# A change to a kernel

A Trainium2 kernel in Tile for eight cores. Each change is traced through the code before it is run; then its result is given, and at the end why.

## The inputs

From the reference program:

~~~python
kernel_name = 'mk_recurrent_d1_jaxref_r8_c8ed87'
~~~

The reference program's inputs, by name, type and shape, before any split over the cores:

~~~text
L0_attn_x: bfloat16 [1, 1024, 512]
L0_attn_wq: bfloat16 [512, 512]
L0_attn_bq: bfloat16 [512]
L0_attn_wk: bfloat16 [512, 128]
L0_attn_bk: bfloat16 [128]
L0_attn_wv: bfloat16 [512, 128]
L0_attn_bv: bfloat16 [128]
L0_ffn_W: bfloat16 [512, 512]
L0_ffn_b: bfloat16 [512]
L0_ffn_A: bfloat16 [8, 512, 16]
L0_ffn_B: bfloat16 [8, 16, 512]
L0_ffn_p_scores: bfloat16 [8]
~~~

## The kernel

This version passes the check below.

~~~python
import contextlib
import numpy as np
import concourse.bass as bass
from concourse import mybir
from concourse.replica_groups import get_cc_xor_peer_info
F32, BF, FH = mybir.dt.float32, mybir.dt.bfloat16, mybir.dt.float16
ALU = mybir.AluOpType
ACTF = mybir.ActivationFunctionType
ET = mybir.EngineType
SHIFT = 45.0
def input_shard_spec():
    return {}
def rope_tables():
    inv = 1.0 / 10000.0 ** (np.arange(0, 16, 2, dtype=np.float32) / 16)
    ang = np.arange(1024, dtype=np.float32)[None, :] * inv[:, None]
    c8, s8 = np.cos(ang), np.sin(ang)
    cs = np.concatenate([c8, c8, -s8, s8]).astype(np.float16)
    return np.tile(cs, (4, 2)), np.ascontiguousarray(cs.T)
def kernel(tc, ins, outs):
    nc = tc.nc
    ins = {k: v[tuple([slice(None)] * len(v.shape))] for k, v in ins.items()}
    x = ins["L0_attn_x"][0]
    out = outs[0][0]
    wq, bq, wk, bk, wv, bv = (ins["L0_attn_" + n] for n in ("wq", "bq", "wk", "bk", "wv", "bv"))
    W, b, A, Bm, ps = (ins["L0_ffn_" + n] for n in ("W", "b", "A", "B", "p_scores"))
    ktab_np, qtab_np = rope_tables()
    ktab_d = nc.inline_tensor(ktab_np, name="ktab")
    qtab_d = nc.inline_tensor(qtab_np, name="qtab")
    id_d = nc.inline_tensor(np.eye(128, dtype=np.float16), name="idh")
    id32_d = nc.inline_tensor(np.eye(128, dtype=np.float32), name="idf")
    with contextlib.ExitStack() as es:
        cst = es.enter_context(tc.sbuf_pool(name="cst", bufs=1))
        wrk = es.enter_context(tc.sbuf_pool(name="wrk", bufs=3))
        pp = es.enter_context(tc.sbuf_pool(name="pp", bufs=5))
        psS = es.enter_context(tc.psum_pool(name="psS", bufs=2))
        psA = es.enter_context(tc.psum_pool(name="psA", bufs=1))
        psW = es.enter_context(tc.psum_pool(name="psW", bufs=2))
        es.enter_context(tc.manual_schedule(engines={ET.PE, ET.Activation, ET.DVE, ET.Pool, ET.SP}))
        def sb(shape, dt, name):
            return cst.tile(shape, dt, name=name)
        xs = [sb([128, 512], BF, f"x{j}") for j in range(8)]
        ktab = sb([128, 1024], FH, "ktab_s")
        qtab = sb([128, 32], FH, "qtab_s")
        idh = sb([128, 128], FH, "idh_s")
        idf = sb([128, 128], F32, "idf_s")
        wk_r = sb([128, 4, 128], BF, "wk_r")
        wv_r = sb([128, 4, 128], BF, "wv_r")
        wq_r = sb([128, 4, 512], BF, "wq_r")
        bqb = sb([1, 2, 512], BF, "bqb")
        bkr = sb([1, 128], BF, "bkr")
        bvb = sb([128, 128], BF, "bvb")
        W_r = sb([128, 4, 512], BF, "W_r")
        A_r = sb([128, 4, 8, 16], BF, "A_r")
        B_r = sb([128, 512], BF, "B_r")
        p_c = sb([128, 1], BF, "p_c")
        wq_v = wq.rearrange("(c p) n -> p c n", p=128)
        def arms():
            for arm in tc.SwitchCoreId([ET.SP], n=128):
                rank = arm.logical % 8
                def lx(j):
                    g = (rank + j) % 8
                    nc.sync.dma_start(out=xs[j][:], in_=x[g * 128:(g + 1) * 128, :])
                yield rank * 128, lx
        nc.scalar.preload_act_table_set("natural_log_exp_and_others")
        for o, lx in arms():
            lx(0)
            lx(1)
        nc.scalar.dma_start(out=idh[:], in_=id_d[:, :])
        nc.scalar.dma_start(out=wk_r[:], in_=wk.rearrange("(c p) n -> p c n", p=128))
        for o, lx in arms():
            nc.sync.dma_start(out=qtab[:], in_=qtab_d[o:o + 128, :])
            nc.sync.dma_start(out=ktab[:, 0:128], in_=ktab_d[:, o:o + 128])
        nc.scalar.dma_start(out=wq_r[:, :, 0:256], in_=wq_v[:, :, 0:256])
        nc.scalar.dma_start(out=wq_r[:, :, 256:512], in_=wq_v[:, :, 256:512])
        tc.no_sync_barrier()
        nc.sync.dma_start(out=wv_r[:], in_=wv.rearrange("(c p) n -> p c n", p=128))
        for o, lx in arms():
            nc.sync.dma_start(out=ktab[:, 128:1024], in_=ktab_d[:, o + 128:o + 1024])
            for j in range(2, 8):
                lx(j)
        warm = sb([128, 512], BF, "warm")
        nc.gpsimd.memset(warm[:], 0.0)
        ones = sb([1, 128], FH, "ones")
        nc.gpsimd.memset(ones[:], 1.0)
        nc.gpsimd.dma_start(out=bqb[:, 0], in_=bq.unsqueeze(0))
        nc.gpsimd.dma_start(out=bkr[:], in_=bk.unsqueeze(0))
        vaug = sb([128, 8, 8, 32], BF, "vaug")
        nc.gpsimd.memset(vaug[:, :, :, 16:32], 0.0)
        nc.gpsimd.memset(vaug[:, :, :, 16:17], 1.0)
        bkx = sb([1, 2, 4, 2, 16], BF, "bkx")
        dst, src = bkx[:].rearrange("p f j u d -> p (f j) u d"), bkr[:].rearrange("p (g d) -> p g d", d=16)
        nc.gpsimd.tensor_copy(out=dst[:, :, 0, :], in_=src)
        for h in range(2):
            nc.gpsimd.tensor_copy(out=dst[:, :, 1, h * 8:h * 8 + 8], in_=src[:, :, 8 - h * 8:16 - h * 8])
        nc.gpsimd.dma_start(out=bqb[:, 1], in_=b.unsqueeze(0))
        for c in range(4):
            nc.gpsimd.dma_start(out=A_r[:, c], in_=A[:, c * 128:(c + 1) * 128, :].rearrange("e p r -> p e r"))
        nc.gpsimd.dma_start(out=B_r[:], in_=Bm.rearrange("e r o -> (e r) o"))
        nc.gpsimd.dma_start(out=p_c[:], in_=ps.unsqueeze(1).broadcast_to([8, 16]).unsqueeze(2))
        nc.gpsimd.dma_start(out=idf[:], in_=id32_d[:, :])
        nc.gpsimd.dma_start(out=bvb[:], in_=bv.unsqueeze(0).broadcast_to([128, 128]))
        nc.gpsimd.dma_start(out=W_r[:], in_=W.rearrange("(c p) n -> p c n", p=128))
        wps = psW.tile([128, 512], F32, name="wps", tag="w")
        for i in range(9):
            nc.tensor.matmul(wps[:], lhsT=warm[:, 0:128], rhs=warm[:], start=True, stop=True)
        wkx = sb([128, 4, 2, 4, 2, 16], BF, "wkx")
        def expand(eng, dst, src):
            eng(out=dst[:, :, 0, :], in_=src)
            for h in range(2):
                eng(out=dst[:, :, 1, h * 8:h * 8 + 8], in_=src[:, :, 8 - h * 8:16 - h * 8])
        def act_copy(out, in_):
            nc.scalar.activation(out=out, in_=in_, func=ACTF.Copy)
        khat = sb([128, 2, 1024], FH, "khat")
        xnT = [sb([128, 4, 128], FH, f"xnT{j}") for j in range(8)]
        xn = [sb([128, 512], FH, f"xn{j}") for j in range(8)]
        mv = sb([128, 8, 2], F32, "mv")
        lv = sb([128, 8], F32, "lv")
        rs = sb([128, 8], F32, "rs")
        epsb = sb([128, 1], F32, "epsb")
        shb = sb([128, 1], F32, "shb")
        nc.vector.memset(epsb[:], 1e-5)
        nc.vector.memset(shb[:], -SHIFT)
        def stats(j):
            st = wrk.tile([128, 6], F32, name="st")
            nc.vector.bn_stats(out=st[:], in_=xs[j][:])
            nc.vector.bn_aggr(out=mv[:, j], in_=st[:])
        def rstd(a, z):
            nc.scalar.activation(out=lv[:, a:z], in_=mv[:, a:z, 1], func=ACTF.Ln, bias=epsb[:])
            nc.scalar.activation(out=rs[:, a:z], in_=lv[:, a:z], func=ACTF.Exp, scale=-0.5)
        def norm(j):
            (nc.vector if j < 1 else nc.gpsimd).tensor_scalar(out=xn[j][:], in0=xs[j][:], scalar1=mv[:, j, 0:1], scalar2=rs[:, j:j + 1],
                                    op0=ALU.subtract, op1=ALU.mult)
        def T(j, act=False):
            tp = psW.tile([128, 4, 128], FH, name="tp", tag="w")
            for c in range(4):
                nc.tensor.transpose(tp[:, c, :], xn[j][:, c * 128:(c + 1) * 128], idh[:])
            (act_copy if act else nc.vector.tensor_copy)(out=xnT[j][:], in_=tp[:])
        def Kmm(j, kp, halves=(0, 1)):
            for f in halves:
                for c in range(4):
                    nc.tensor.matmul(kp[:, f, :], lhsT=wkx[:, c, f].rearrange("p j u d -> p (j u d)"),
                                     rhs=xnT[j][:, c, :], start=c == 0, stop=c == 3)
        def Kev(j, kp, halves=(0, 1)):
            for f in halves:
                nc.vector.scalar_tensor_tensor(out=khat[:, f, j * 128:(j + 1) * 128], in0=kp[:, f], scalar=bkc[:, f:f + 1],
                                               in1=ktab[:, j * 128:(j + 1) * 128], op0=ALU.add, op1=ALU.mult)
        def K(j):
            kp = psW.tile([128, 2, 128], F32, name="kp", tag="w")
            Kmm(j, kp)
            Kev(j, kp)
        def V(j, act=False):
            vp = psW.tile([128, 128], F32, name="vp", tag="w")
            for c in range(4):
                nc.tensor.matmul(vp[:], lhsT=xnT[j][:, c, :], rhs=wv_r[:, c, :], start=c == 0, stop=c == 3)
            (act_copy if act else nc.vector.tensor_copy)(out=vaug[:, j, :, 0:16], in_=vp[:].rearrange("p (g d) -> p g d", d=16))
        qh = sb([128, 2, 4, 128], FH, "qh")
        qr = sb([128, 2, 4, 4, 2, 2, 8], FH, "qr")
        def qbias(f, qp):
            nc.tensor.matmul(qp[:, f * 256:(f + 1) * 256], lhsT=ones[:], rhs=bqb[:, 0, f * 256:(f + 1) * 256],
                             start=True, stop=False)
        def qmm(f, qp):
            for c in range(4):
                nc.tensor.matmul(qp[:, f * 256:(f + 1) * 256], lhsT=xnT[0][:, c, :], rhs=wq_r[:, c, f * 256:(f + 1) * 256],
                                 start=False, stop=c == 3)
        def qrope(f, qp):
            qv = qp[:, f * 256:(f + 1) * 256].rearrange("p (h d) -> p h d", d=16)
            t1 = wrk.tile([128, 4, 4, 16], FH, name="t1")
            t2 = wrk.tile([128, 4, 4, 16], FH, name="t2")
            cosb = qtab[:, 0:16].unsqueeze(1).broadcast_to([128, 16, 16])
            nc.vector.tensor_tensor(out=t1[:].rearrange("p j r d -> p (j r) d"), in0=qv, in1=cosb, op=ALU.mult)
            t2v = t2[:].rearrange("p j r d -> p (j r) d")
            for h in range(2):
                sinb = qtab[:, 16 + h * 8:24 + h * 8].unsqueeze(1).broadcast_to([128, 16, 8])
                nc.vector.tensor_tensor(out=t2v[:, :, h * 8:h * 8 + 8], in0=qv[:, :, 8 - h * 8:16 - h * 8], in1=sinb, op=ALU.mult)
            o = qr[:, f].rearrange("p r j u h e -> p r j u (h e)")
            for u in range(2):
                nc.vector.tensor_tensor(out=o[:, :, :, u], in0=t1[:].rearrange("p j r d -> p r j d"),
                                        in1=t2[:].rearrange("p j r d -> p r j d"), op=ALU.add)
        def qT(f, pool, tag):
            qt = pool.tile([128, 4, 128], FH, name=f"qt{f}", tag=tag)
            for r in range(4):
                nc.tensor.transpose(qt[:, r, :], qr[:, f, r].rearrange("p j u h e -> p (j u h e)"), idh[:])
            nc.vector.tensor_copy(out=qh[:, f], in_=qt[:])
        order = [(j, f) for j in range(6) for f in range(2)] + [(6, 0), (7, 0), (6, 1), (7, 1)]
        units = [(j, f, jj) for j, f in order for jj in range(2)]
        acc = {}
        Sb, Pb = {}, {}
        def QK(i):
            j, f, jj = units[i]
            S = Sb[i] = psS.tile([128, 2, 512], F32, name="S")
            for u in range(2):
                g = jj * 2 + u
                nc.tensor.matmul(S[:, u, :], lhsT=khat[32 * g:32 * g + 32, f, j * 128:(j + 1) * 128],
                                 rhs=qh[32 * g:32 * g + 32, f].rearrange("p r q -> p (r q)"),
                                 start=True, stop=True, tile_position=(32 * g, 0))
        def EXP(i):
            P = Pb[i] = pp.tile([128, 2, 512], BF, name="P")
            nc.scalar.activation(out=P[:], in_=Sb[i][:], func=ACTF.Exp, scale=0.25, bias=-SHIFT)
        seen = {}
        def PV(i):
            j, f, jj = units[i]
            if f not in acc:
                acc[f] = psA.tile([128, 4, 128], F32, name=f"acc{f}", tag=f"a{f}")
            for u in range(2):
                g = jj * 2 + u
                n = seen.get((f, g), 0)
                seen[(f, g)] = n + 1
                nc.tensor.matmul(acc[f][32 * g:32 * g + 32].rearrange("p r q -> p (r q)"),
                                 lhsT=vaug[:, j, f * 4 + g, :], rhs=Pb[i][:, u, :],
                                 start=n == 0, stop=n == 7, tile_position=(0, 32 * g))
        g_t = sb([128, 512], F32, "g_t")
        xg = sb([128, 512], F32, "xg")
        WT = sb([128, 4, 512], BF, "WT")
        z = sb([128, 512], F32, "z")
        m = sb([128, 512], F32, "m")
        uT = sb([128, 128], FH, "uT")
        idb = sb([128, 128], BF, "idb")
        def wT(c):
            wp = psW.tile([128, 512], BF, name="wp", tag="w")
            for o in range(4):
                nc.tensor.transpose(wp[:, o * 128:(o + 1) * 128], W_r[:, o, c * 128:(c + 1) * 128], idb[:])
            nc.vector.tensor_copy(out=WT[:, c, :], in_=wp[:])
        def ffz():
            zp = psW.tile([128, 512], F32, name="zp", tag="w")
            for c in range(4):
                nc.tensor.matmul(zp[:], lhsT=xnT[0][:, c, :], rhs=WT[:, c, :], start=c == 0, stop=False)
            nc.tensor.matmul(zp[:], lhsT=ones[:], rhs=bqb[:, 1], start=False, stop=True)
            nc.vector.tensor_copy(out=z[:], in_=zp[:])
        def ffu():
            up = psW.tile([128, 128], F32, name="up", tag="w")
            for c in range(4):
                nc.tensor.matmul(up[:], lhsT=A_r[:, c].rearrange("p e r -> p (e r)"), rhs=xnT[0][:, c, :],
                                 start=c == 0, stop=c == 3)
            nc.vector.tensor_scalar(out=uT[:], in0=up[:], scalar1=p_c[:], scalar2=None, op0=ALU.mult)
        def ffm():
            mp = psW.tile([128, 512], F32, name="mp", tag="w")
            nc.tensor.matmul(mp[:], lhsT=uT[:], rhs=B_r[:], start=True, stop=True)
            nc.vector.tensor_copy(out=m[:], in_=mp[:])
        fs = {}
        def ffn1():
            n2 = sb([128, 2], F32, "n2")
            junk = sb([128, 512], F32, "junk")
            nc.vector.scalar_tensor_tensor(out=junk[:], in0=z[:], scalar=1.0, in1=z[:], op0=ALU.mult, op1=ALU.mult,
                                           accum_out=n2[:, 0:1])
            nc.vector.scalar_tensor_tensor(out=junk[:], in0=m[:], scalar=1.0, in1=m[:], op0=ALU.mult, op1=ALU.mult,
                                           accum_out=n2[:, 1:2])
            nc.vector.tensor_scalar(out=n2[:], in0=n2[:], scalar1=1e-18, scalar2=None, op0=ALU.max)
            ln = sb([128, 2], F32, "ln")
            nr = sb([128, 2], F32, "nr")
            fs.update(n2=n2, ln=ln, nr=nr)
        def ffn2():
            nc.scalar.activation(out=fs["ln"][:], in_=fs["n2"][:], func=ACTF.Ln)
            nc.scalar.activation(out=fs["nr"][:], in_=fs["ln"][:], func=ACTF.Exp, scale=0.5)
        def ffn3():
            nr = fs["nr"]
            gm = sb([128, 1], F32, "gm")
            nc.vector.tensor_scalar(out=gm[:], in0=nr[:, 1:2], scalar1=1e-6, scalar2=None, op0=ALU.add)
            nc.vector.reciprocal(out=gm[:], in_=gm[:])
            nc.vector.scalar_tensor_tensor(out=gm[:], in0=gm[:], scalar=0.5, in1=nr[:, 0:1], op0=ALU.mult, op1=ALU.mult)
            nc.vector.tensor_scalar(out=gm[:], in0=gm[:], scalar1=1.0, scalar2=None, op0=ALU.min)
            h = fs["h"] = sb([128, 512], F32, "h")
            nc.vector.scalar_tensor_tensor(out=h[:], in0=m[:], scalar=gm[:], in1=z[:], op0=ALU.mult, op1=ALU.add)
        def ffn4():
            e = fs["e"] = sb([128, 512], F32, "e")
            nc.scalar.activation(out=e[:], in_=fs["h"][:], func=ACTF.Exp, scale=-1.0)
        def ffn5():
            e, h = fs["e"], fs["h"]
            nc.vector.tensor_scalar(out=e[:], in0=e[:], scalar1=1.0, scalar2=None, op0=ALU.add)
            for q in range(4):
                sl = slice(q * 128, (q + 1) * 128)
                nc.vector.reciprocal(out=e[:, sl], in_=e[:, sl])
            nc.vector.tensor_tensor(out=g_t[:], in0=h[:], in1=e[:], op=ALU.mult)
            gv = g_t[:].rearrange("p (g r d) -> p g r d", r=4, d=16)
            bb = bvb[:].rearrange("p (g d) -> p g d", d=16)
            xv = xg[:].rearrange("p (g r d) -> p g r d", r=4, d=16)
            for r in range(4):
                nc.gpsimd.tensor_tensor(out=xv[:, :, r], in0=gv[:, :, r], in1=bb, op=ALU.mult)
            nc.gpsimd.tensor_tensor(out=xg[:], in0=xg[:], in1=xs[0][:], op=ALU.add)
        ob = [sb([128, 256], BF, f"ob{f}") for f in range(2)]
        rcv = [sb([128, 7, 256], BF, f"rcv{f}") for f in range(2)]
        for f in range(2):
            nc.gpsimd.memset(rcv[f][:], 0.0)
        def fin(f):
            ac = sb([128, 4, 128], F32, f"ac{f}")
            nc.vector.tensor_copy(out=ac[:], in_=acc[f][:])
            Tt = psW.tile([128, 4, 4, 32], F32, name="T", tag="w")
            for r in range(4):
                nc.tensor.transpose(Tt[:, r].rearrange("q j e -> q (j e)"), ac[:, r, :], idf[:])
            rc = sb([128, 4, 4], F32, f"rc{f}")
            nc.vector.reciprocal(out=rc[:].unsqueeze(3), in_=Tt[:, :, :, 16:17])
            s = sb([128, 4, 4, 16], F32, f"s{f}")
            nc.vector.tensor_tensor(out=s[:], in0=Tt[:, :, :, 0:16].rearrange("q r j d -> q j r d"),
                                    in1=rc[:].rearrange("q r j -> q j r").unsqueeze(3).broadcast_to([128, 4, 4, 16]), op=ALU.mult)
            s2 = s[:].rearrange("q j r d -> q (j r d)")
            nc.vector.tensor_tensor(out=s2, in0=s2, in1=g_t[:, f * 256:(f + 1) * 256], op=ALU.mult)
            nc.vector.tensor_tensor(out=ob[f][:], in0=s2, in1=xg[:, f * 256:(f + 1) * 256], op=ALU.add)
        def gather(f, tcc):
            for arm in tc.SwitchCoreId([ET.Pool], n=128):
                rank = arm.logical % 8
                if rank == 0:
                    tcc.wait_entry_barrier(synchronizes=[rcv[f][:]])
                    n = 0
                    for r in range(1, 8):
                        n += get_cc_xor_peer_info(arm.logical - rank + r, r).peer_dma_mask.bit_count()
                    tcc.wait_inc(tcc.sems[f], n, acquire=[rcv[f][:]])
                else:
                    p = get_cc_xor_peer_info(arm.logical, rank)
                    tcc.remote_dma(rcv[f][:, rank - 1, :], ob[f][:], remote_sem=tcc.sems[f], pid=p.peer_pid,
                                   routing_id=p.peer_routing_id, dma_engine_mask=p.peer_dma_mask)
            nc.sync.dma_start(out=out[0:128, f * 256:(f + 1) * 256], in_=ob[f][:])
            nc.sync.dma_start(out=out[128:1024, f * 256:(f + 1) * 256].rearrange("(s p) c -> p s c", p=128),
                              in_=rcv[f][:])
        stats(0)
        rstd(0, 1)
        norm(0)
        expand(act_copy, wkx[:].rearrange("p c f j u d -> p (c f j) u d"), wk_r[:].rearrange("p c (g d) -> p (c g) d", d=16))
        T(0)
        stats(1)
        qp = psA.tile([128, 512], F32, name="qp", tag="a1")
        qbias(0, qp)
        qmm(0, qp)
        rstd(1, 2)
        norm(1)
        bkp = psA.tile([128, 2], F32, name="bkp", tag="a0")
        for f in range(2):
            nc.tensor.matmul(bkp[:, f:f + 1], lhsT=bkx[:, f].rearrange("p j u d -> p (j u d)"), rhs=ones[:, 0:1],
                             start=True, stop=True)
        bkc = sb([128, 2], F32, "bkc")
        act_copy(bkc[:], bkp[:])
        kp0 = psW.tile([128, 2, 128], F32, name="kp", tag="w")
        Kmm(0, kp0)
        qbias(1, qp)
        qmm(1, qp)
        qrope(0, qp)
        Kev(0, kp0, (0,))
        V(0, act=True)
        qT(0, psA, "a0")
        QK(0)
        QK(1)
        T(1, act=True)
        EXP(0)
        qrope(1, qp)
        Kev(0, kp0, (1,))
        EXP(1)
        qT(1, psW, "w")
        QK(2)
        QK(3)
        K(1)
        PV(0)
        PV(1)
        V(1)
        pieces = {}
        def at(i, *fns):
            pieces.setdefault(i, []).extend(fns)
        at(2, lambda: stats(2), lambda: rstd(2, 3), lambda: norm(2), lambda: T(2))
        at(4, lambda: K(2), lambda: stats(3), lambda: stats(4))
        at(5, lambda: rstd(3, 5), lambda: norm(3))
        at(6, lambda: V(2), lambda: T(3), lambda: norm(4), lambda: stats(5), lambda: stats(6))
        at(7, lambda: rstd(5, 7), lambda: norm(5), lambda: norm(6))
        at(8, lambda: K(3), lambda: stats(7))
        at(9, lambda: rstd(7, 8), lambda: norm(7))
        at(10, lambda: V(3), lambda: T(4), lambda: nc.vector.tensor_copy(out=idb[:], in_=idh[:]))
        at(11, lambda: wT(0))
        at(12, lambda: K(4))
        at(13, lambda: wT(1))
        at(14, lambda: V(4), lambda: T(5))
        at(15, lambda: wT(2))
        at(16, lambda: K(5))
        at(17, lambda: wT(3))
        at(18, lambda: V(5), lambda: T(6))
        at(19, lambda: ffu())
        at(20, lambda: K(6), lambda: T(7))
        at(21, lambda: ffz())
        at(22, lambda: K(7), lambda: V(6))
        at(23, lambda: ffm(), lambda: ffn1())
        at(24, lambda: V(7), ffn2, ffn3)
        at(25, ffn4, ffn5)
        with tc.collective(replica_groups=[list(range(8))], shared_outs=[r[:] for r in rcv], sems=2) as tcc:
            for i in range(2, 32):
                EXP(i)
                if i + 2 < 32:
                    QK(i + 2)
                if i % 2 == 1:
                    PV(i - 1)
                    PV(i)
                for fn in pieces.get(i, []):
                    fn()
                if i == 28:
                    fin(0)
                    gather(0, tcc)
            fin(1)
            gather(1, tcc)
~~~

## The check

Each version is built for the chip and then run in the instruction-level simulator with its race detector on. The run must end, and the outputs must be finite and agree with the reference within bounds. A version can fail by a data race, a semaphore race, a deadlock, NaN or inf, wrong values, a read of memory that it has not written, or a refusal by the build. The simulator fills memory that was never written with NaN and refuses most reads of bytes that still belong to an earlier tile. Tile gives a tile its slot at its first write; tiles of one tag take their slots in the order in which the code first writes them, while other ready work may be reordered; a deadlock over slots is found when the kernel is built.

## Change 1, to the kernel above

~~~diff
--- before.py
+++ after.py
@@ -100,9 +100,13 @@
         nc.gpsimd.dma_start(out=idf[:], in_=id32_d[:, :])
         nc.gpsimd.dma_start(out=bvb[:], in_=bv.unsqueeze(0).broadcast_to([128, 128]))
         nc.gpsimd.dma_start(out=W_r[:], in_=W.rearrange("(c p) n -> p c n", p=128))
-        wps = psW.tile([128, 512], F32, name="wps", tag="w")
-        for i in range(9):
-            nc.tensor.matmul(wps[:], lhsT=warm[:, 0:128], rhs=warm[:], start=True, stop=True)
+        Sb, Pb = {}, {}
+        for i in range(2):
+            Sb[i] = psS.tile([128, 2, 512], F32, name="S")
+        def dummy(n, cols=512):
+            for i in range(n):
+                nc.tensor.matmul(Sb[1][:, 1, 0:cols], lhsT=warm[:, 0:128], rhs=warm[:, 0:cols], start=True, stop=True)
+        dummy(8)
         wkx = sb([128, 4, 2, 4, 2, 16], BF, "wkx")
         def expand(eng, dst, src):
             eng(out=dst[:, :, 0, :], in_=src)
@@ -114,7 +118,7 @@
         xnT = [sb([128, 4, 128], FH, f"xnT{j}") for j in range(8)]
         xn = [sb([128, 512], FH, f"xn{j}") for j in range(8)]
         mv = sb([128, 8, 2], F32, "mv")
-        lv = sb([128, 8], F32, "lv")
+        lv = sb([128, 1], F32, "lv")
         rs = sb([128, 8], F32, "rs")
         epsb = sb([128, 1], F32, "epsb")
         shb = sb([128, 1], F32, "shb")
@@ -124,11 +128,15 @@
             st = wrk.tile([128, 6], F32, name="st")
             nc.vector.bn_stats(out=st[:], in_=xs[j][:])
             nc.vector.bn_aggr(out=mv[:, j], in_=st[:])
-        def rstd(a, z):
-            nc.scalar.activation(out=lv[:, a:z], in_=mv[:, a:z, 1], func=ACTF.Ln, bias=epsb[:])
-            nc.scalar.activation(out=rs[:, a:z], in_=lv[:, a:z], func=ACTF.Exp, scale=-0.5)
+        def rstd0():
+            nc.scalar.activation(out=lv[:], in_=mv[:, 0, 1:2], func=ACTF.Ln, bias=epsb[:])
+            nc.scalar.activation(out=rs[:, 0:1], in_=lv[:], func=ACTF.Exp, scale=-0.5)
+        def LNs(j):
+            stats(j)
+            nc.gpsimd.tensor_scalar(out=rs[:, j:j + 1], in0=mv[:, j, 1:2], scalar1=1e-5, scalar2=-0.5,
+                                    op0=ALU.add, op1=ALU.pow)
         def norm(j):
-            (nc.vector if j < 1 else nc.gpsimd).tensor_scalar(out=xn[j][:], in0=xs[j][:], scalar1=mv[:, j, 0:1], scalar2=rs[:, j:j + 1],
+            nc.vector.tensor_scalar(out=xn[j][:], in0=xs[j][:], scalar1=mv[:, j, 0:1], scalar2=rs[:, j:j + 1],
                                     op0=ALU.subtract, op1=ALU.mult)
         def T(j, act=False):
             tp = psW.tile([128, 4, 128], FH, name="tp", tag="w")
@@ -156,14 +164,14 @@
         qh = sb([128, 2, 4, 128], FH, "qh")
         qr = sb([128, 2, 4, 4, 2, 2, 8], FH, "qr")
         def qbias(f, qp):
-            nc.tensor.matmul(qp[:, f * 256:(f + 1) * 256], lhsT=ones[:], rhs=bqb[:, 0, f * 256:(f + 1) * 256],
+            nc.tensor.matmul(qp[f][:], lhsT=ones[:], rhs=bqb[:, 0, f * 256:(f + 1) * 256],
                              start=True, stop=False)
         def qmm(f, qp):
             for c in range(4):
-                nc.tensor.matmul(qp[:, f * 256:(f + 1) * 256], lhsT=xnT[0][:, c, :], rhs=wq_r[:, c, f * 256:(f + 1) * 256],
+                nc.tensor.matmul(qp[f][:], lhsT=xnT[0][:, c, :], rhs=wq_r[:, c, f * 256:(f + 1) * 256],
                                  start=False, stop=c == 3)
         def qrope(f, qp):
-            qv = qp[:, f * 256:(f + 1) * 256].rearrange("p (h d) -> p h d", d=16)
+            qv = qp[f][:].rearrange("p (h d) -> p h d", d=16)
             t1 = wrk.tile([128, 4, 4, 16], FH, name="t1")
             t2 = wrk.tile([128, 4, 4, 16], FH, name="t2")
             cosb = qtab[:, 0:16].unsqueeze(1).broadcast_to([128, 16, 16])
@@ -184,10 +192,11 @@
         order = [(j, f) for j in range(6) for f in range(2)] + [(6, 0), (7, 0), (6, 1), (7, 1)]
         units = [(j, f, jj) for j, f in order for jj in range(2)]
         acc = {}
-        Sb, Pb = {}, {}
         def QK(i):
             j, f, jj = units[i]
-            S = Sb[i] = psS.tile([128, 2, 512], F32, name="S")
+            if i > 1:
+                Sb[i] = psS.tile([128, 2, 512], F32, name="S")
+            S = Sb[i]
             for u in range(2):
                 g = jj * 2 + u
                 nc.tensor.matmul(S[:, u, :], lhsT=khat[32 * g:32 * g + 32, f, j * 128:(j + 1) * 128],
@@ -244,13 +253,10 @@
                                            accum_out=n2[:, 0:1])
             nc.vector.scalar_tensor_tensor(out=junk[:], in0=m[:], scalar=1.0, in1=m[:], op0=ALU.mult, op1=ALU.mult,
                                            accum_out=n2[:, 1:2])
-            nc.vector.tensor_scalar(out=n2[:], in0=n2[:], scalar1=1e-18, scalar2=None, op0=ALU.max)
-            ln = sb([128, 2], F32, "ln")
             nr = sb([128, 2], F32, "nr")
-            fs.update(n2=n2, ln=ln, nr=nr)
+            fs.update(n2=n2, nr=nr)
         def ffn2():
-            nc.scalar.activation(out=fs["ln"][:], in_=fs["n2"][:], func=ACTF.Ln)
-            nc.scalar.activation(out=fs["nr"][:], in_=fs["ln"][:], func=ACTF.Exp, scale=0.5)
+            nc.gpsimd.tensor_scalar(out=fs["nr"][:], in0=fs["n2"][:], scalar1=0.0, scalar2=0.5, op0=ALU.max, op1=ALU.pow)
         def ffn3():
             nr = fs["nr"]
             gm = sb([128, 1], F32, "gm")
@@ -266,10 +272,7 @@
         def ffn5():
             e, h = fs["e"], fs["h"]
             nc.vector.tensor_scalar(out=e[:], in0=e[:], scalar1=1.0, scalar2=None, op0=ALU.add)
-            for q in range(4):
-                sl = slice(q * 128, (q + 1) * 128)
-                nc.vector.reciprocal(out=e[:, sl], in_=e[:, sl])
-            nc.vector.tensor_tensor(out=g_t[:], in0=h[:], in1=e[:], op=ALU.mult)
+            nc.vector.tensor_tensor(out=g_t[:], in0=h[:], in1=e[:], op=ALU.divide)
             gv = g_t[:].rearrange("p (g r d) -> p g r d", r=4, d=16)
             bb = bvb[:].rearrange("p (g d) -> p g d", d=16)
             xv = xg[:].rearrange("p (g r d) -> p g r d", r=4, d=16)
@@ -310,77 +313,82 @@
             nc.sync.dma_start(out=out[0:128, f * 256:(f + 1) * 256], in_=ob[f][:])
             nc.sync.dma_start(out=out[128:1024, f * 256:(f + 1) * 256].rearrange("(s p) c -> p s c", p=128),
                               in_=rcv[f][:])
+        qp = [psA.tile([128, 256], F32, name=f"qp{f}", tag=f"a{f}") for f in range(2)]
         stats(0)
-        rstd(0, 1)
+        rstd0()
         norm(0)
         expand(act_copy, wkx[:].rearrange("p c f j u d -> p (c f j) u d"), wk_r[:].rearrange("p c (g d) -> p (c g) d", d=16))
+        qbias(0, qp)
         T(0)
-        stats(1)
-        qp = psA.tile([128, 512], F32, name="qp", tag="a1")
-        qbias(0, qp)
+        LNs(1)
         qmm(0, qp)
-        rstd(1, 2)
-        norm(1)
-        bkp = psA.tile([128, 2], F32, name="bkp", tag="a0")
+        kp0 = psW.tile([128, 2, 128], F32, name="kp", tag="w")
+        Kmm(0, kp0)
+        qrope(0, qp)
+        bkp = psW.tile([128, 2], F32, name="bkp", tag="w")
         for f in range(2):
             nc.tensor.matmul(bkp[:, f:f + 1], lhsT=bkx[:, f].rearrange("p j u d -> p (j u d)"), rhs=ones[:, 0:1],
                              start=True, stop=True)
         bkc = sb([128, 2], F32, "bkc")
         act_copy(bkc[:], bkp[:])
-        kp0 = psW.tile([128, 2, 128], F32, name="kp", tag="w")
-        Kmm(0, kp0)
         qbias(1, qp)
         qmm(1, qp)
-        qrope(0, qp)
-        Kev(0, kp0, (0,))
         V(0, act=True)
-        qT(0, psA, "a0")
+        dummy(3)
+        Kev(0, kp0)
+        norm(1)
+        qT(0, psW, "w")
         QK(0)
         QK(1)
-        T(1, act=True)
+        T(1)
         EXP(0)
         qrope(1, qp)
-        Kev(0, kp0, (1,))
         EXP(1)
         qT(1, psW, "w")
+        LNs(2)
         QK(2)
+        K(1)
+        norm(2)
+        LNs(3)
         QK(3)
-        K(1)
         PV(0)
         PV(1)
-        V(1)
         pieces = {}
         def at(i, *fns):
             pieces.setdefault(i, []).extend(fns)
-        at(2, lambda: stats(2), lambda: rstd(2, 3), lambda: norm(2), lambda: T(2))
-        at(4, lambda: K(2), lambda: stats(3), lambda: stats(4))
-        at(5, lambda: rstd(3, 5), lambda: norm(3))
-        at(6, lambda: V(2), lambda: T(3), lambda: norm(4), lambda: stats(5), lambda: stats(6))
-        at(7, lambda: rstd(5, 7), lambda: norm(5), lambda: norm(6))
-        at(8, lambda: K(3), lambda: stats(7))
-        at(9, lambda: rstd(7, 8), lambda: norm(7))
-        at(10, lambda: V(3), lambda: T(4), lambda: nc.vector.tensor_copy(out=idb[:], in_=idh[:]))
-        at(11, lambda: wT(0))
-        at(12, lambda: K(4))
-        at(13, lambda: wT(1))
-        at(14, lambda: V(4), lambda: T(5))
-        at(15, lambda: wT(2))
-        at(16, lambda: K(5))
-        at(17, lambda: wT(3))
-        at(18, lambda: V(5), lambda: T(6))
-        at(19, lambda: ffu())
-        at(20, lambda: K(6), lambda: T(7))
-        at(21, lambda: ffz())
-        at(22, lambda: K(7), lambda: V(6))
-        at(23, lambda: ffm(), lambda: ffn1())
-        at(24, lambda: V(7), ffn2, ffn3)
-        at(25, ffn4, ffn5)
+        for j in range(8):
+            u0 = 4 * j
+            if 2 <= j + 1 < 8:
+                at(u0, lambda j=j: K(j + 1))
+            if j + 4 < 8:
+                at(u0, lambda j=j: LNs(j + 4))
+            if j + 3 < 8:
+                at(u0 + 1, lambda j=j: norm(j + 3))
+            if j + 1 < 7:
+                at(u0 + 2, lambda j=j: V(j + 1))
+            if j + 2 < 8:
+                at(u0 + 2, lambda j=j: T(j + 2))
+        at(20, lambda: T(7))
+        pieces[18] = [lambda: V(5), lambda: T(6)]
+        pieces[22] = [lambda: V(6), lambda: K(7)]
+        pieces[24] = [lambda: V(7)]
+        at(7, lambda: nc.vector.tensor_copy(out=idb[:], in_=idh[:]), lambda: wT(0))
+        at(9, lambda: wT(1))
+        at(11, lambda: wT(2))
+        at(13, lambda: wT(3))
+        at(15, ffu)
+        at(17, ffz)
+        at(19, ffm, ffn1, ffn2)
+        at(21, ffn3)
+        at(22, ffn4)
+        at(23, ffn5)
         with tc.collective(replica_groups=[list(range(8))], shared_outs=[r[:] for r in rcv], sems=2) as tcc:
-            for i in range(2, 32):
-                EXP(i)
-                if i + 2 < 32:
+            for i in range(0, 32):
+                if i > 1:
+                    EXP(i)
+                if 4 <= i + 2 < 32:
                     QK(i + 2)
-                if i % 2 == 1:
+                if i % 2 == 1 and i > 1:
                     PV(i - 1)
                     PV(i)
                 for fn in pieces.get(i, []):
~~~

### Trace

1. Hunks in order.
- `wps` (pool `psW`, tag `w`) goes. `Sb[0]` and `Sb[1]` are declared early, and `dummy` writes `Sb[1][:, 1]`.
- `lv` shrinks to [128,1]. `rstd` becomes `rstd0` (ACT, column 0) and `LNs(j)` (DVE stats, then Pool add and pow into `rs[:, j]`).
- `norm` is always on DVE.
- `qp` becomes two [128,256] tiles under tags `a0` and `a1`; `QK` uses the early tiles for i = 0, 1.
- `ffn1/2` lose `ln`; Pool does max and pow. `ffn5` uses `ALU.divide`.
- The prologue is reordered; `bkp` and `qt0` move to tag `w`.
- `pieces` is regenerated and the loop starts at 0.

2. PSUM space. `psS` has 2 slots of 4 KiB per partition, 4 banks; `a0` and `a1` take one each; `psW` takes 2. That is 8 of 8. `qp[f]` is 1 KiB, within the bank that `acc[f]` already needs.

3. Early `Sb` tiles. First writes run `Sb[1]` (dummy), then `Sb[0]` (`QK(0)`), then `Sb[2]`. Does the swapped order block? `QK(2)` needs a slot freed by `EXP(0)` or `EXP(1)`. Both precede `EXP(2)` on ACT and need only `QK(0)` and `QK(1)`, which precede `QK(2)` on PE. Even if it must have `Sb[1]`'s slot, it waits only for `EXP(1)`. `QK(3)` takes the other slot.

4. Does `EXP(1)` read dummy data or unwritten bytes? `QK(1)` has g = 2, 3 and writes `S[:, 0, :]` and `S[:, 1, :]`, each 128 partitions by 512 columns with `start=True`. Both banks are fully overwritten, and the dummy zeros in bank 1 are lost.

5. Row tiles. The dummy uses all 128 rows and `QK(1)` u=1 uses rows 96-127 in the same bank. The PSUM page of the Trainium skill warns that different row tiles must not write one bank at once. `QK(0)` and `QK(1)` wait for `qh[:, 0]`, a DVE copy of `qt0`. Its transposes come after `dummy(3)` on PE, and the TensorE page says matmuls start and complete in program order. The dummy has therefore finished before either QK starts.

6. Tag `w` in the prologue: `tp0`, `kp0`, `bkp`, `vp`, `qt0`, `tp1`, `qt1`, `kp1`. `kp0` stays live until `Kev(0, kp0)`, which is written after `V(0)`. `bkp` takes `tp0`'s slot after the DVE copy; `vp` can take `bkp`'s after the ACT copy into `bkc`. Suppose instead `vp` had to have `kp0`'s slot: PE would wait for Kev on DVE. DVE before Kev holds the two memsets, stats(0), norm(0), the T(0) copy, stats(1) and `qrope(0)`. None needs `V(0)`, and `bkc` on ACT precedes the `V(0)` copy. There is no cycle under either choice. `qt0` follows; its DVE copy comes after norm(1), which waits for Pool's `rs[1]`, itself dependent on stats(1), earlier on DVE.

7. `tp1` is copied on DVE after `qt0`, then `qrope(1)` reads `qp[1]`, whose matmuls are far earlier on PE. `qt1` and `kp1` are emptied in the same order as PE fills them. Later tiles of the tag are each filled and emptied inside one piece, so every wait points backward in the code.

8. Tags `a0` and `a1`. `qp[0]` is first written by `qbias(0)`, now before T(0); it needs only `ones` and the `bqb` DMA, both from Pool. `qmm(0)` accumulates with `start=False` in its own bank; the T(0) transposes go to another bank, so the bits are not cleared between. `acc[0]` is first written at `PV(0)`, after `qrope(0)` released `qp[0]`. `acc[1]` comes at `PV(2)`, i = 3, after `qrope(1)`. Separate banks mean that `qbias(1)`'s start touches nothing of group 0.

9. Names. `bkc` is assigned before the single `Kev(0, kp0)`. `rs[:, 0]` is from `rstd0`, `rs[:, 1..7]` from `LNs`. LNs runs for 1, 2, 3 in the prologue and for 4 at i=0, 5 at 4, 6 at 8, 7 at 12. norm runs for 1, 2 in the prologue, 3 at i=1, 4 at 5, 5 at 9, 6 at 13, 7 at 17. Each norm follows its LNs.

10. Generated schedule. V(1), T(2) at 2; K(2) at 4; V(2), T(3) at 6; K(3) at 8; V(3), T(4) at 10; K(4) at 12; V(4), T(5) at 14; K(5) at 16. Piece 18 is reset to V(5), T(6); 20 holds K(6), T(7); 22 is reset to V(6), K(7), which drops the second T(7); 24 is reset to V(7). The `lambda j=j` binds each j.

11. Are these early enough? `QK(4)` at i=2 uses K(1) from the prologue. `QK(8)` at i=6 follows K(2) at 4. `QK(24)` at 22 follows K(6) at 20, and `QK(26)` at 24 follows K(7) at 22. `PV(4)` at 5 follows V(1); `PV(24)` at 25 follows V(6); `PV(26)` at 27 follows V(7).

12. Loop ends. i=0 and 1 run only pieces: `4 <= i + 2` and `i > 1` suppress repeated QK, EXP and PV. At i=2, `QK(4)`; at i=29, `QK(31)`; at i=31, `PV(30)`, `PV(31)`. Each `(f, g)` still gets 8 products, so start at n=0 and stop at n=7 hold.

13. FFN chain. `idb` and wT(0) at 7, wT(1..3) at 9, 11, 13, `ffu` 15, `ffz` 17, `ffm`, `ffn1`, `ffn2` 19, `ffn3` 21, `ffn4` 22, `ffn5` 23. `nr` is created in `ffn1` and written by `ffn2` before `ffn3`. `fin(0)` at 28 reads `g_t` and `xg` afterwards. All new Pool work precedes `gather(0)`.

14. New operands. Pool's pow reads SBUF only (`mv`, `n2`), never PSUM. Its bases are variance plus 1e-5 and max(n2, 0), so no NaN; n2 = 0 gives 0, and `ffn3` adds 1e-6 before the reciprocal. The divide has denominator 1 + exp(-h) ≥ 1. The Trainium skill does not list pow for GpSimd or divide for a two-tensor VectorE instruction; this legality is the residue that the printed lines cannot settle.

15. Weighing. No cycle, stale read or lost accumulation has appeared. The riskiest new access is the dummy writing `Sb[1]` ahead of QK(1); `start=True` over both banks, with the wait on `qh`, closes it. The remaining doubt is the two ALU operations. A pass is forecast.

Verdict before the run: it passes the check (chance of passing: 82 in 100).

### Result

The version was refused by the build.

~~~text
AssertionError: tensor_scalar on nc.gpsimd: op0=add and op1=pow must each be one of bypass, add, subtract, mult, max, min, is_equal, is_gt, is_ge, is_le, is_lt, the Pool engine's TENSOR_SCALAR op set (neuron-cc: NCC_IXCG966 "Instruction engine check failed (Pool)"; a bit-vector op pair is a Vector-engine-only form there, NCC_IBIR766). not_equal and the bit-vector ops run on nc.vector.tensor_scalar; divide, pow, mod and abs_max on neither engine's tensor_scalar
~~~

## Trying a fix

The message refuses a `tensor_scalar` on `nc.gpsimd` with `op0=add and op1=pow`. That is the instruction which change 1 put into `LNs(j)`, with scalars 1e-5 and -0.5. Step 14 only left its legality open. The message's op set for Pool has no pow, and its last sentence denies pow on both engines' `tensor_scalar`, so moving the line to `nc.vector` would not help. `ffn2` holds the same slip with `op0=ALU.max, op1=ALU.pow`. A repair must supply (variance + 1e-5)^-0.5 and the square root of `n2` without pow in a `tensor_scalar`. ScalarE already does the first in `rstd0` by Ln and Exp, under the preloaded table set. The same pair serves both places, with a floor of 1e-18 before Ln. The message names `tensor_scalar` alone, so `tensor_tensor` with `ALU.divide` stays.

~~~diff
--- before.py
+++ after.py
@@ -134,6 +134,6 @@
         def LNs(j):
             stats(j)
-            nc.gpsimd.tensor_scalar(out=rs[:, j:j + 1], in0=mv[:, j, 1:2], scalar1=1e-5, scalar2=-0.5,
-                                    op0=ALU.add, op1=ALU.pow)
+            nc.scalar.activation(out=lv[:], in_=mv[:, j, 1:2], func=ACTF.Ln, bias=epsb[:])
+            nc.scalar.activation(out=rs[:, j:j + 1], in_=lv[:], func=ACTF.Exp, scale=-0.5)
         def norm(j):
             nc.vector.tensor_scalar(out=xn[j][:], in0=xs[j][:], scalar1=mv[:, j, 0:1], scalar2=rs[:, j:j + 1],
@@ -257,5 +257,7 @@
             fs.update(n2=n2, nr=nr)
         def ffn2():
-            nc.gpsimd.tensor_scalar(out=fs["nr"][:], in0=fs["n2"][:], scalar1=0.0, scalar2=0.5, op0=ALU.max, op1=ALU.pow)
+            nc.vector.tensor_scalar(out=fs["n2"][:], in0=fs["n2"][:], scalar1=1e-18, scalar2=None, op0=ALU.max)
+            nc.scalar.activation(out=fs["nr"][:], in_=fs["n2"][:], func=ACTF.Ln)
+            nc.scalar.activation(out=fs["nr"][:], in_=fs["nr"][:], func=ACTF.Exp, scale=0.5)
         def ffn3():
             nr = fs["nr"]
~~~

No pow is left, and both replacements use forms that the passing kernel had. The new ScalarE work waits only for DVE statistics written earlier in the code, and each `norm` follows its `LNs`, so no cycle arises. `lv` is reused by one engine in order, and no tile is added. The main risk is a second refusal, of `ALU.divide` in `ffn5`, which the first one may have hidden; a smaller one is the reordered prologue, never yet built. Chance of passing: 73 in 100.

The patched version stopped with an error in the simulator.

~~~text
concourse.bass_interp.WorkerFailure: Worker process crashed during simulation: 1 (exit code 1), 2 (exit code 1), 3 (exit code 1), 4 (exit code 1), 5 (exit code 1), 6 (exit code 1), 7 (exit code 1), 8 (exit code 1)
Worker 1 raised NotImplementedError: DVE TensorTensor wait:S[DVE_88]>=85 out=[dt.float32@g_t_1614_set:[[512, 128], [1, 512]]] in=[dt.float32@h_2102_set:[[512, 128], [1, 512]], dt.float32@e_2126_set:[[512, 128], [1, 512]]] op=AluOpType.divide  update:S[DVE_88]++1 layer=timed_kernel: divide has no VectorE implementation on trn2 (neuron-cc rejects it); use GpSimd
(The other workers' errors are in this exception's `raised`, and on stderr.)
~~~

### A second try, on top of the first

The first try's cause held: the pow refusal is gone, the build now completes and the run starts. Behind it was a second fault, the divide that the forecast named as a risk. Worker 1's message names a DVE TensorTensor with output `g_t`, inputs `h` and `e`, 128 partitions by 512 float32 each, and `op=AluOpType.divide`, which it says has no VectorE implementation on trn2. Only `ffn5` has it; change 1 put it in place of the reciprocals and the product. All eight workers stopped; the error of worker 1 alone is printed. The repair must supply h / (1 + exp(-h)). The message points to GpSimd, but `reciprocal` and `mult` on `nc.vector` are proved by the passing kernel and leave the Pool queue ahead of `gather(0)` unchanged. One reciprocal covers all 512 columns. No other divide is left.

~~~diff
--- before.py
+++ after.py
@@ -275,5 +275,6 @@
             e, h = fs["e"], fs["h"]
             nc.vector.tensor_scalar(out=e[:], in0=e[:], scalar1=1.0, scalar2=None, op0=ALU.add)
-            nc.vector.tensor_tensor(out=g_t[:], in0=h[:], in1=e[:], op=ALU.divide)
+            nc.vector.reciprocal(out=e[:], in_=e[:])
+            nc.vector.tensor_tensor(out=g_t[:], in0=h[:], in1=e[:], op=ALU.mult)
             gv = g_t[:].rearrange("p (g r d) -> p g r d", r=4, d=16)
             bb = bvb[:].rearrange("p (g d) -> p g d", d=16)
~~~

Both operations ran in the passing kernel, and `e` is rewritten in place by the engine that wrote it last. The denominator is at least 1, so no NaN arises. No tile, slot or semaphore is added. Every ALU operation left now appears in the passing kernel. What remains unseen includes `fin`, both gathers and the comparison with the reference. Change 1 left the bodies of `fin` and `gather` alone, so a pass is likely. Chance of passing: 88 in 100.

The patched version passed the check.

The pass confirms both repairs for values and order in the simulator; the patched version was not run on a chip. The patch cures both faults and gives up the moves of both roots to Pool and the divide. The first forecast's "waits only for DVE statistics" is false: in `ffn2`, Ln waits for the VectorE `max` on `n2`, and each Exp waits for its Ln. The two repairs of pow were run only together; the last patch changed the divide alone.

## Why change 1 failed

Two rules decide the case, and both come from the tools' messages. An ALU operation is legal only for a given instruction form on a given engine. For Pool's `tensor_scalar`, both operation slots are tested against the allowed set when the kernel is built. `LNs(1)` in the prologue is emitted first, so the build never reached `ffn2`.

The second rule is that a divide of two tensors has no VectorE implementation on trn2. The build let that line through, and the simulator stopped when it came to execute it. Acceptance by the build is therefore no proof that an operation exists on its engine.

Before the change nothing met either rule. The kernel took both roots by Ln and Exp on ScalarE and formed the quotient by a VectorE `reciprocal` and a product. It had no `ALU.pow` and no `ALU.divide` anywhere.

On a chip. The build refuses this version, so no program exists and nothing reaches a chip.

The trace in hindsight. Step 14 went wrong. It looked at "Pool's pow reads SBUF only", at NaN in the base and at the range of the denominator, then noted that neither pow nor the two-tensor divide had a listed legality, and carried both into a forecast of a pass. Both doubts proved real. The kernel before the change has neither operation, so the new lines had no accepted precedent; its Pool `tensor_scalar` in `norm` used only subtract and mult. That was the place to put the weight, whereas step 15 ranked the early dummy writes into `Sb[1]` as the riskiest access.

Steps 8 and 11 hold on the schedule: by `units`, `acc[1]` is first written at `PV(2)`, i = 3, as step 8 says, and `QK(26)` at 24 follows K(7) at 22, as step 11 says. The patched version keeps that schedule and passes. Step 14's max(n2, 0) was enough for pow, but the return to Ln needs a floor above 0, which the patched version sets at 1e-18.

To carry over. When a change brings in a new ALU operation or moves one to another engine, check that operation against what that instruction form allows on that engine, both slots of a two-operation `tensor_scalar` included: pow is in neither engine's `tensor_scalar`, and VectorE has no two-tensor divide on trn2, even where the build lets it through.
